# A change to a kernel

A Trainium2 kernel in raw Bass for eight cores. Each change is traced through the code before it is run; then its result is given, and at the end why.

## The inputs

From the reference program:

~~~python
kernel_name = 'mk_seq_preln_d1_jaxref_1024_941ef7'
def setup_inputs(seed: int = 0):
    np.random.seed(seed)
    _w = jnp.asarray
    def _L0_attn_setup():
        import jax, jax.numpy as jnp
        import numpy as np
        INF_APPROX = 1e+30
        ROTARY_BASE = 10000.0
        D_HEAD = 128
        def _rope(x, base=ROTARY_BASE):
            _, length, _, width = x.shape
            half = width // 2
            positions = jnp.arange(length, dtype=x.dtype)
            dims = jnp.arange(half, dtype=x.dtype)
            ang_freqs = jnp.power(base, -dims / half)
            radians = positions[:, None] * ang_freqs[None, :]
            cos = jnp.cos(radians)[None, :, None, :]
            sin = jnp.sin(radians)[None, :, None, :]
            even, odd = jnp.split(x, 2, axis=-1)
            return jnp.concatenate([even * cos - odd * sin, even * sin + odd * cos], axis=-1)
        key = jax.random.key(seed)
        k1, k2, k3, k4, k5 = jax.random.split(key, 5)
        B, T, M, H, D = (2, 4096, 1024, 8, 128)
        n_layer = 24
        x = jax.random.normal(k1, (B, T, M), dtype=jnp.float32)
        std_qkv = M ** (-0.5)
        std_o = (M * 2 * n_layer) ** (-0.5)
        w_aq = jnp.zeros((M, H, D), dtype=jnp.float32)
        w_ak = std_qkv * jax.random.normal(k3, (M, H, D), dtype=jnp.float32)
        w_av = std_qkv * jax.random.normal(k4, (M, H, D), dtype=jnp.float32)
        w_ao = std_o * jax.random.normal(k5, (H, D, M), dtype=jnp.float32)
        return {'x': x, 'w_aq': w_aq, 'w_ak': w_ak, 'w_av': w_av, 'w_ao': w_ao}
    _L0_attn_in = _L0_attn_setup()
    def _L0_ffn_setup():
        import jax, jax.numpy as jnp
        import numpy as np
        D, H, E, K, S = (1024, 2048, 8, 2, 1)
        B, L = (4, 2048)
        key = jax.random.key(seed)
        ks = jax.random.split(key, 9)
        std = 0.02
        return {'x': jax.random.normal(ks[0], (B, L, D), dtype=jnp.float32), 'router_w': jax.random.normal(ks[1], (E, D), dtype=jnp.float32) * std, 'experts_bias': jnp.zeros((E,), dtype=jnp.float32), 'w1': jax.random.normal(ks[2], (E, D, H), dtype=jnp.float32) * std, 'w3': jax.random.normal(ks[3], (E, D, H), dtype=jnp.float32) * std, 'w2': jax.random.normal(ks[4], (E, H, D), dtype=jnp.float32) * std, 'sw1': jax.random.normal(ks[5], (S, D, H), dtype=jnp.float32) * std, 'sw3': jax.random.normal(ks[6], (S, D, H), dtype=jnp.float32) * std, 'sw2': jax.random.normal(ks[7], (S, H, D), dtype=jnp.float32) * std}
    _L0_ffn_in = _L0_ffn_setup()
    _d = {
        "L0_attn_x": _L0_attn_in["x"],
        "L0_attn_w_aq": _L0_attn_in["w_aq"],
        "L0_attn_w_ak": _L0_attn_in["w_ak"],
        "L0_attn_w_av": _L0_attn_in["w_av"],
        "L0_attn_w_ao": _L0_attn_in["w_ao"],
        "L0_ffn_router_w": _L0_ffn_in["router_w"],
        "L0_ffn_experts_bias": _L0_ffn_in["experts_bias"],
        "L0_ffn_w1": _L0_ffn_in["w1"],
        "L0_ffn_w3": _L0_ffn_in["w3"],
        "L0_ffn_w2": _L0_ffn_in["w2"],
        "L0_ffn_sw1": _L0_ffn_in["sw1"],
        "L0_ffn_sw3": _L0_ffn_in["sw3"],
        "L0_ffn_sw2": _L0_ffn_in["sw2"],
    }
    _x0 = _d["L0_attn_x"]
    _d["L0_attn_x"] = jax.random.normal(jax.random.fold_in(jax.random.key(seed), 1), (8, 2048, 1024), dtype=_x0.dtype)
    del _x0
    return _d
~~~

## The kernel

This version passes the check below. Parts that the changes do not touch are left out, as marked.

~~~python
import numpy as np
import ml_dtypes
import concourse.bass as bass
import concourse.mybir as mybir
from concourse.bass_utils import run_bass_kernel_spmd
from contextlib import ExitStack
F32 = mybir.dt.float32
BF16 = mybir.dt.bfloat16
I32 = mybir.dt.int32
AF = mybir.ActivationFunctionType
ALU = mybir.AluOpType
AX = mybir.AxisListType
T = 2048
DM = 1024
NH = 8
DH = 128
NE = 8
HF = 2048
KC = DM // 128
NTT = T // 128
NB = 39
NSH = NTT
NBLK = NSH + NB
NEG = -1e30
EPS = 1e-5
VP = 130
XR = 10
SKIP = 8192
def host_consts():
# ... lines 30 to 37 left out
    ident = np.eye(128)
    tri = np.where(r[:, None] > r[None, :], NEG, 0.0)
    rot = np.zeros((128, 128))
    rot[r[:64], r[:64] + 64] = -1.0
    rot[r[:64] + 64, r[:64]] = 1.0
    before = np.where(r[:, None] < r[None, :], 1.0, 0.0)
    cb = np.concatenate([ident, tri, rot.T, before, np.ones((128, 128))], 1).astype(ml_dtypes.bfloat16)
    row = np.concatenate([8.0 - np.arange(8), 128.0 * np.arange(16), np.arange(NB)])
    cf = np.concatenate([np.tile(row, (128, 1)), np.arange(2)[None, :] * 128 + r[:, None],
                         np.arange(8)[None, :] * 128 + r[:, None], np.full((128, 1), -0.5),
                         np.full((128, 1), 0.5)], 1).astype(np.float32)
    ci = (np.arange(NTT)[None, :] * 128 + r[:, None]).astype(np.int32)
    tb0 = np.zeros((NB * 128, 2), dtype=np.int32)
    tb0[:, 0] = T + np.tile(r, NB)
    return {"c_csn": csn, "c_b": np.ascontiguousarray(cb), "c_f": np.ascontiguousarray(cf),
            "c_i": np.ascontiguousarray(ci), "c_tb": tb0,
            "c_zf": np.zeros((128, DM), dtype=np.float32),
            "c_zb": np.zeros((128, DM), dtype=ml_dtypes.bfloat16)}
NCF = 8 + 16 + NB + 2 + 8 + 2
def build_nc():
    nc = bass.Bass("TRN2", target_bir_lowering=False)
    def inp(name, shape, dt):
        return nc.dram_tensor(name, shape, dt, kind="ExternalInput").ap()
    x_d = inp("x", [T, DM], F32)
    wq_d = inp("wq", [128, 8192], F32)
    wk_d = inp("wk", [128, 8192], F32)
    wv_d = inp("wv", [128, 8192], F32)
    wo_d = inp("wo", [128, 8192], F32)
    rw_d = inp("rw", [128, 64], F32)
    eb_d = inp("eb", [NE], F32)
    w13_d = inp("w13", [(NE + 1) * 2 * 128, 16384], F32)
    w2_d = inp("w2", [(NE + 1) * 8 * 128, 2048], F32)
    csn_d = inp("c_csn", [128, 2 * T], F32)
    cb_d = inp("c_b", [128, 640], BF16)
    cf_d = inp("c_f", [128, NCF], F32)
    ci_d = inp("c_i", [128, NTT], I32)
    tb0_d = inp("c_tb", [NB * 128, 2], I32)
    zf_d = inp("c_zf", [128, DM], F32)
    zb_d = inp("c_zb", [128, DM], BF16)
    out_d = nc.dram_tensor("out", [T + 128, DM], F32, kind="ExternalOutput").ap()
    w13b_d = nc.dram_tensor("w13b", [(NE - 1) * 2 * 128, 16384], BF16).ap()
    xn2_d = nc.dram_tensor("xn2", [T + 128, DM], BF16).ap()
    tb_d = nc.dram_tensor("tb", [NB * 128, 2], I32).ap()
    def sb(name, n, dt=BF16):
        return nc.alloc_sbuf_tensor(name, [128, n], dt)
    w13 = sb("w13s", 32768)
    w2v = sb("w2v", NTT * NH * VP)
    ot = sb("ot", 8 * T)
    wvo = sb("wvo", 8192)
    al = sb("al", 21504)
    xr_t = sb("xr", 3 * DM, F32)
    xn_t = sb("xn", 2 * DM)
    cb = sb("cb", 640)
    cf = sb("cf", NCF, F32)
    rwT = sb("rwT", 64)
    bias_rep = sb("bias_rep", 8, F32)
    stat = sb("stat", 4 * 12, F32)
    mv = sb("mv", 4 * 2, F32)
    lnp = sb("lnp", 4 * 3, F32)
    mxs = sb("mxs", 8, F32)
    negm = sb("negm", 2, F32)
    rl = sb("rl", 8, F32)
    lg = sb("lg", 128, F32)
    ci = sb("ci", NTT, I32)
    wvo_f = wvo[:, :].bitcast(F32)
    wvo_i = wvo[:, :].bitcast(I32)
    r_c, r_oh1, r_oh2 = (wvo_f[:, i * 128:(i + 1) * 128] for i in range(3))
    r_m = wvo_f[:, 384:480]
    r_e = wvo_f[:, 480:512]
    r_b = wvo_f[:, 512:512 + NB * 3]
    r_sel = wvo[:, 1280:1408]
    slot_i = wvo_i[:, 704:736]
    pk = wvo_i[:, 736:800]
    idx13 = wvo_i[:, 800:800 + NB * 2]
    idx2 = wvo_i[:, 960:960 + NB * 8]
    tbl = wvo_i[:, 1280:1280 + NB * 2]
    identb, trimask, rotm = cb[:, 0:128], cb[:, 128:256], cb[:, 256:384]
    beforem, onesm = cb[:, 384:512], cb[:, 512:640]
    w8 = cf[:, 0:8]
    thr = cf[:, 8:24]
    iob = cf[:, 24:24 + NB]
    pcol13 = cf[:, 24 + NB:26 + NB]
    pcol2 = cf[:, 26 + NB:34 + NB]
    mhalf = cf[:, 34 + NB:35 + NB]
    phalf = cf[:, 35 + NB:36 + NB]
    wq_s = w13[:, 0:8192]
    wk_s = w13[:, 8192:16384]
    xnT = w13[:, 16384:32768]
    va = w2v[:, :].rearrange("p (t h c) -> p t h c", t=NTT, h=NH)
    w2_s = w2v[:, 0:16384]
    def qk_s(h, which):
        o = (h % 2) * 4096 + which * 2048
        return al[:, o:o + 2048]
# ... lines 131 to 133 left out
    qb = [al[:, 14336 + i * 512:14336 + (i + 1) * 512] for i in range(2)]
    sq = [al[:, 15360 + i * 512:15360 + (i + 1) * 512] for i in range(2)]
    obf = [al[:, 16384 + i * 512:16384 + (i + 1) * 512] for i in range(2)]
    alf = al[:, :].bitcast(F32)
    t1a = [alf[:, 8704 + i * 512:8704 + (i + 1) * 512] for i in range(2)]
    t1b = [alf[:, 9728 + i * 512:9728 + (i + 1) * 512] for i in range(2)]
    xn2T = [al[:, i * 1024:(i + 1) * 1024] for i in range(XR)]
    eo = [al[:, 10240 + i * 512:10240 + (i + 1) * 512] for i in range(4)]
    eoT = [al[:, 12288 + i * 2048:12288 + (i + 1) * 2048] for i in range(2)]
    slu = [al[:, 16384 + i * 512:16384 + (i + 1) * 512] for i in range(2)]
    yt = [alf[:, 8704 + i * 1024:8704 + (i + 1) * 1024] for i in range(2)]
    xr = [xr_t[:, i * DM:(i + 1) * DM] for i in range(3)]
    xn = [xn_t[:, i * DM:(i + 1) * DM] for i in range(2)]
    otf = ot[:, :].bitcast(F32)
    xl = [otf[:, i * DM:(i + 1) * DM] for i in range(8)]
    def xs_of(g):
        return xl[g % 8] if g < NTT else xr[g % 3]
    xrb = xr_t[:, :].bitcast(BF16)
    xgT = [xrb[:, i * 1024:(i + 1) * 1024] for i in range(2)]
    yt3 = yt + [xr[2]]
    def yt_of(n):
        return yt[n % 2] if n < NSH else yt3[(n - NSH) % 3]
    def yt_free(n):
        return n - 1 if n < NSH + 2 else n - 2
    ps = [nc.alloc_psum_tensor(f"ps{i}", [128, 512], F32).ap() for i in range(8)]
    psb = [p[:, :].bitcast(BF16) for p in ps]
    stack = ExitStack()
    nc._ch_stack = stack
    def sem(name):
        return stack.enter_context(nc.semaphore(name))
    ld_c = sem("ld_c")
    ld_ci = sem("ld_ci")
    ld_xl = [sem(f"ld_xl{i}") for i in range(8)]
    ld_w = [sem(f"ld_w{i}") for i in range(3)]
    ld_wo = sem("ld_wo")
    ld_tab = sem("ld_tab")
    ld_x = [sem(f"ld_x{i}") for i in range(3)]
    init_d = sem("init_d")
    st_x2 = [sem(f"st_x2{i}") for i in range(3)]
    st_xn = [sem(f"st_xn{i}") for i in range(2)]
    precast = sem("precast")
    ls13 = [sem(f"ls13_{i}") for i in range(4)]
    ls2 = [sem(f"ls2_{i}") for i in range(8)]
    l13 = [sem(f"l13_{i}") for i in range(2)]
    st_w = [sem(f"st_w{i}") for i in range(2)]
    cp_w = sem("cp_w")
    l2 = [sem(f"l2_{i}") for i in range(8)]
    ld_xg = [sem(f"ld_xg{i}") for i in range(2)]
    acc_y = sem("acc_y")
    sc_tb = sem("sc_tb")
    ld_tb = sem("ld_tb")
    vone = sem("vone")
    ln_st = sem("ln_st")
    ln_ag = sem("ln_ag")
    ln_pl = sem("ln_pl")
    xn_act = sem("xn_act")
    ln_tp = sem("ln_tp")
    ln_te = sem("ln_te")
    v_pe = sem("v_pe")
    v_evd = sem("v_evd")
    v_eva = sem("v_eva")
    pj_pe = sem("pj_pe")
    rp_qb = sem("rp_qb")
    rp_rot = sem("rp_rot")
    rp_cos = sem("rp_cos")
    rp_sin = sem("rp_sin")
    rp_out = sem("rp_out")
    sq_pl = sem("sq_pl")
    nm_pe = sem("nm_pe")
    mx_dve = sem("mx_dve")
    ng_pl = sem("ng_pl")
    sc_pe = sem("sc_pe")
    ex_act = sem("ex_act")
    pv_pe = sem("pv_pe")
    rl_dve = sem("rl_dve")
    o_ev = sem("o_ev")
    ot_pe = sem("ot_pe")
    ot_ev = sem("ot_ev")
    wo_pe = sem("wo_pe")
    x2_dve = sem("x2_dve")
    lg_pe = sem("lg_pe")
    lg_ev = sem("lg_ev")
    rt = sem("rt")
    rt_act = sem("rt_act")
    rt_pe = sem("rt_pe")
    a_pe = sem("a_pe")
    si_act = sem("si_act")
    eo_dve = sem("eo_dve")
    tp_pe = sem("tp_pe")
    te_dve = sem("te_dve")
    w2f_pe = sem("w2f_pe")
    y_act = sem("y_act")
    y_dve = sem("y_dve")
    xt_pe = sem("xt_pe")
    xt_act = sem("xt_act")
    RT_SEL = 15
    RT_SLOT = 37
    RT_IDX = 54
    def steps(h):
        s = 0
        for qc in range(4):
            for kt in range(4 * qc + 4):
                yield s, qc, kt
                s += 1
    QSTART = (0, 4, 12, 24)
    def sp_prog(e):
        e.dma_start(out=cb[:, :], in_=cb_d).then_inc(ld_c, 16)
        e.dma_start(out=cf[:, :], in_=cf_d).then_inc(ld_c, 16)
        for tt in range(NTT):
            if tt >= 8:
                e.wait_ge(xn_act, tt - 7)
            e.dma_start(out=xl[tt % 8], in_=x_d[tt * 128:(tt + 1) * 128, :]).then_inc(ld_xl[tt % 8], 16)
        e.dma_start(out=ci[:, :], in_=ci_d).then_inc(ld_ci, 16)
        e.dma_start(out=bias_rep[:, :],
                    in_=eb_d.rearrange("(a b) -> a b", a=1).broadcast_to([128, 8])).then_inc(ld_ci, 16)
        for g in range(NTT, NTT + 3):
            e.dma_start(out=xr[g % 3], in_=x_d[(g - 16) * 128:(g - 15) * 128, :]).then_inc(ld_x[g % 3], 16)
        e.dma_start(out=tb_d, in_=tb0_d).then_inc(init_d, 16)
        e.dma_start(out=xn2_d[T:T + 128, :], in_=zb_d).then_inc(init_d, 16)
        e.dma_start(out=out_d[T:T + 128, :], in_=zf_d).then_inc(init_d, 16)
        for tt in range(NTT):
            g = NTT + tt
            e.wait_ge(x2_dve, 2 * tt + 2)
            e.dma_start(out=out_d[tt * 128:(tt + 1) * 128, :], in_=xr[g % 3]).then_inc(st_x2[g % 3], 16)
            e.wait_ge(xn_act, g + 1)
            e.dma_start(out=xn2_d[tt * 128:(tt + 1) * 128, :], in_=xn[tt % 2]).then_inc(st_xn[tt % 2], 16)
            if tt + 3 < NTT:
                e.wait_ge(st_x2[g % 3], 16 * (tt // 3 + 1))
                e.dma_start(out=xr[g % 3], in_=x_d[(tt + 3) * 128:(tt + 4) * 128, :]).then_inc(ld_x[g % 3], 16)
        e.wait_ge(sc_tb, 16 * 32)
        e.dma_start(out=tbl[:, :].rearrange("p (b c) -> p b c", c=2),
                    in_=tb_d.rearrange("(b p) c -> p b c", p=128)).then_inc(ld_tb, 16)
        for i in range(3):
            e.wait_ge(st_x2[i], 16 * len(range((i - 16) % 3, 16, 3)))
        e.wait_ge(init_d, 48)
        e.wait_ge(acc_y, 16 * NBLK)
    def pool_ln(e, g):
        p = lnp[:, (g % 4) * 3:(g % 4) * 3 + 3]
        m = mv[:, (g % 4) * 2:(g % 4) * 2 + 2]
        e.wait_ge(ln_ag, g + 1)
        if g >= 4:
            e.wait_ge(xn_act, g - 3)
        e.tensor_scalar_add(p[:, 0:1], m[:, 1:2], EPS).then_inc(ln_pl, 1)
        e.wait_ge(ln_pl, 3 * g + 1)
        e.tensor_tensor(p[:, 1:2], p[:, 0:1], mhalf, ALU.pow).then_inc(ln_pl, 1)
        e.wait_ge(ln_pl, 3 * g + 2)
        e.tensor_scalar(p[:, 2:3], m[:, 0:1], p[:, 1:2], -1.0, ALU.mult, ALU.mult).then_inc(ln_pl, 1)
    def pool_rope(e, r):
        h, which, ts = r // 8, (r % 8) // 4, r % 4
        dst = qk_s(h, which)[:, ts * 512:(ts + 1) * 512]
        e.wait_ge(rp_cos, r + 1)
        e.wait_ge(rp_sin, r + 1)
        e.tensor_add(dst, t1a[r % 2], t1b[r % 2]).then_inc(rp_out, 1)
        e.wait_ge(rp_out, r + 1)
        if r >= 2:
            e.wait_ge(nm_pe, r - 1)
        e.tensor_mul(sq[r % 2], dst, dst).then_inc(sq_pl, 1)
    def pool_bound(e, h):
        nm = negm[:, h % 2:h % 2 + 1]
        e.wait_ge(mx_dve, 2 * h + 2)
        if h >= 2:
            e.wait_ge(ex_act, 40 * (h - 1))
        e.tensor_mul(mxs[:, 2:3], mxs[:, 0:1], mxs[:, 1:2]).then_inc(ng_pl, 1)
        e.wait_ge(ng_pl, 4 * h + 1)
        e.tensor_scalar_add(mxs[:, 3:4], mxs[:, 2:3], 1e-30).then_inc(ng_pl, 1)
        e.wait_ge(ng_pl, 4 * h + 2)
        e.tensor_tensor(mxs[:, 4:5], mxs[:, 3:4], phalf, ALU.pow).then_inc(ng_pl, 1)
        e.wait_ge(ng_pl, 4 * h + 3)
        e.tensor_scalar_mul(nm, mxs[:, 4:5], -1.02 / DH).then_inc(ng_pl, 1)
    def pool_precast(e, i):
        e.dma_start(out=w13b_d[(i - 4) * 64:(i - 3) * 64, :], in_=w13_d[i * 64:(i + 1) * 64, :],
                    max_dma_last_dim=8192).then_inc(precast, 16)
    def pool_acc(e, lim, n):
        e.wait_ge(y_act, n + 1)
        e.wait_ge(y_dve, n + 1)
        if n > 0:
            e.wait_ge(acc_y, 16 * n)
        if n < NSH:
            g = NTT + n
            e.wait_ge(st_x2[g % 3], 16 * (n // 3 + 1))
            e.dma_start(out=out_d[n * 128:(n + 1) * 128, :], in_=yt_of(n),
                        accum_op=ALU.add).then_inc(acc_y, 16)
        else:
            b = n - NSH
            if b == 0:
                e.wait_ge(init_d, 48)
            e.indirect_dma_start(out=out_d, out_offset=bass.IndirectOffsetOnAxis(ap=tbl[:, 2 * b:2 * b + 1], axis=0),
                                 in_=yt_of(n), in_offset=None, bounds_check=lim, oob_is_err=True,
                                 compute_op=ALU.add).then_inc(acc_y, 16)
    def pool_g13(e, lim, b, k):
        e.wait_ge(a_pe, 4 * (NSH + b - 1) + 2 * k + 2)
        e.indirect_dma_start(out=w13[:, k * 16384:(k + 1) * 16384], out_offset=None, in_=w13b_d,
                             in_offset=bass.IndirectOffsetOnAxis(ap=idx13[:, 2 * b + k:2 * b + k + 1], axis=0),
                             bounds_check=lim, oob_is_err=False).then_inc(l13[k], 16)
    def pool_stage(e, c):
        e.wait_ge(wo_pe, 32)
        e.dma_start(out=ot[:, c * 8192:(c + 1) * 8192], in_=w13_d[0:128, c * 8192:(c + 1) * 8192],
                    max_dma_last_dim=8192).then_inc(st_w[c], 16)
    def pool_w2first(e, j):
        e.wait_ge(w2f_pe, 8 * (NSH - 1) + j + 1)
        e.dma_start(out=w2_s[:, j * 2048:(j + 1) * 2048],
                    in_=w2_d[j * 128:(j + 1) * 128, :]).then_inc(l2[j], 16)
    def pool_g2(e, lim, b, j):
        e.wait_ge(w2f_pe, 8 * (NSH + b - 1) + j + 1)
        e.indirect_dma_start(out=w2_s[:, j * 2048:(j + 1) * 2048], out_offset=None, in_=w2_d[0:NE * 1024, :],
                             in_offset=bass.IndirectOffsetOnAxis(ap=idx2[:, 8 * b + j:8 * b + j + 1], axis=0),
                             bounds_check=lim, oob_is_err=False).then_inc(l2[j], 16)
    def pool_xg(e, lim, b):
        if b >= 2:
            e.wait_ge(xt_pe, b - 1)
        e.indirect_dma_start(out=xn[b % 2], out_offset=None, in_=xn2_d,
                             in_offset=bass.IndirectOffsetOnAxis(ap=tbl[:, 2 * b:2 * b + 1], axis=0),
                             bounds_check=lim, oob_is_err=True).then_inc(ld_xg[b % 2], 16)
    def pool_prog(e):
        limt = e.to_reg(T + 127)
        lims = e.to_reg(NB * 128 - 1)
        lim13 = e.to_reg((NE - 1) * 256 - 1)
        lim2 = e.to_reg(NE * 1024 - 1)
        e.dma_start(out=wvo[:, :], in_=wv_d, max_dma_last_dim=8192).then_inc(ld_w[0], 16)
        e.dma_start(out=wq_s, in_=wq_d, max_dma_last_dim=8192).then_inc(ld_w[1], 16)
        e.dma_start(out=wk_s, in_=wk_d, max_dma_last_dim=8192).then_inc(ld_w[2], 16)
        e.dma_start(out=al[:, 8192:12288], in_=csn_d, max_dma_last_dim=8192).then_inc(ld_tab, 16)
        e.dma_start(out=rwT[:, :], in_=rw_d).then_inc(ld_tab, 16)
        e.memset(va[:, :, :, 128:129], 1.0).then_inc(vone, 1)
        e.wait_ge(ld_c, 32)
        npc = 4
        for g in range(NTT):
            pool_ln(e, g)
            if g in (7, 11, 15):
                pool_precast(e, npc)
                npc += 1
        for r in range(64):
# ... lines 366 to 371 left out
            if r == 7:
                e.wait_ge(v_pe, 32)
                e.dma_start(out=wvo[:, :], in_=wo_d, max_dma_last_dim=8192).then_inc(ld_wo, 16)
        e.wait_ge(pj_pe, 64)
        for c in range(4):
            i = NE * 2 + c // 2
            e.dma_start(out=w13[:, c * 8192:(c + 1) * 8192],
                        in_=w13_d[i * 128:(i + 1) * 128, (c % 2) * 8192:(c % 2 + 1) * 8192],
                        max_dma_last_dim=8192).then_inc(ls13[c], 16)
        e.wait_ge(pv_pe, 320)
        for j in range(8):
            i = NE * 8 + j
            e.dma_start(out=w2_s[:, j * 2048:(j + 1) * 2048],
                        in_=w2_d[i * 128:(i + 1) * 128, :]).then_inc(ls2[j], 16)
        pool_ln(e, 16)
        pool_ln(e, 17)
        for n in range(NSH):
            if 2 * n + 2 < NTT:
                pool_ln(e, 16 + 2 * n + 2)
            if n >= 1:
                pool_acc(e, limt, n - 1)
            if 2 * n + 3 < NTT:
                pool_ln(e, 16 + 2 * n + 3)
            if npc < NE * 4:
                pool_precast(e, npc)
                npc += 1
            if n == 10:
                e.wait_ge(init_d, 48)
                e.wait_ge(rt, RT_SLOT)
            if 10 <= n < 14:
                for i in range(8 * (n - 10), 8 * (n - 9)):
                    e.indirect_dma_start(
                        out=tb_d, out_offset=bass.IndirectOffsetOnAxis(ap=slot_i[:, i:i + 1], axis=0),
                        in_=pk[:, 2 * i:2 * i + 2], in_offset=None,
                        bounds_check=lims, oob_is_err=True).then_inc(sc_tb, 16)
            if n == 14:
                e.wait_ge(ld_tb, 16)
                e.wait_ge(st_xn[0], 128)
                e.wait_ge(st_xn[1], 128)
                e.wait_ge(ln_tp, 32)
                pool_xg(e, limt, 0)
                pool_xg(e, limt, 1)
            if n in (9, 11):
                pool_stage(e, (n - 9) // 2)
            if n == NSH - 1:
                for c in (2, 3):
                    e.wait_ge(a_pe, 4 * n + c + 1)
                    e.dma_start(out=w13[:, c * 8192:(c + 1) * 8192],
                                in_=w13_d[128:256, (c % 2) * 8192:(c % 2 + 1) * 8192],
                                max_dma_last_dim=8192).then_inc(l13[1], 16)
        for n in range(NSH, NBLK):
            b = n - NSH
            e.wait_ge(a_pe, 4 * n + 1)
            if b > 1:
                pool_g2(e, lim2, b - 1, 6)
                pool_g2(e, lim2, b - 1, 7)
            if b == 0:
                for j in range(8):
                    pool_w2first(e, j)
                e.wait_ge(rt, RT_IDX)
                e.wait_ge(precast, 16 * 28)
            if b + 1 < NB:
                pool_g13(e, lim13, b + 1, 0)
            if b > 0:
                for j in range(3):
                    pool_g2(e, lim2, b, j)
            pool_acc(e, limt, n - 1)
            e.wait_ge(a_pe, 4 * n + 3)
            if b + 2 < NB:
                pool_xg(e, limt, b + 2)
            if b > 0:
                for j in range(3, 6):
                    pool_g2(e, lim2, b, j)
            if b + 1 < NB:
                pool_g13(e, lim13, b + 1, 1)
        pool_g2(e, lim2, NB - 1, 6)
        pool_g2(e, lim2, NB - 1, 7)
        pool_acc(e, limt, NBLK - 1)
    def pe_proj(e, r, k0, k1):
        h, which, ts = r // 8, (r % 8) // 4, r % 4
        w = wq_s if which == 0 else wk_s
        if k0 == 0:
            if r >= 2:
                e.wait_ge(rp_cos, r - 1)
                e.wait_ge(rp_qb, r - 1)
            else:
                e.wait_ge(v_evd, 16)
                e.wait_ge(v_eva, 16)
                e.wait_ge(ln_te, 16)
            e.wait_ge(ld_w[1 + which], 16)
        for kc in range(k0, k1):
            mm = e.matmul(ps[r % 2], w[:, kc * 1024 + h * 128:kc * 1024 + (h + 1) * 128],
                          xnT[:, kc * T + ts * 512:kc * T + ts * 512 + 512], start=kc == 0, stop=kc == KC - 1)
            if kc == KC - 1:
                mm.then_inc(pj_pe, 1)
    def pe_rot(e, r, n_ot):
        e.wait_ge(rp_qb, r + 1)
        if r > 0:
            e.wait_ge(rp_sin, r)
        if n_ot > 0:
            e.wait_ge(ot_ev, n_ot)
        e.matmul(ps[2], rotm, qb[r % 2], start=True, stop=True).then_inc(rp_rot, 1)
    def pe_nrm(e, r):
        e.wait_ge(sq_pl, r + 1)
        if r % 4 == 0 and r > 0:
            e.wait_ge(mx_dve, r // 4)
        e.matmul(ps[3], onesm, sq[r % 2], start=r % 4 == 0, stop=r % 4 == 3).then_inc(nm_pe, 1)
# ... lines 479 to 505 left out
    def pe_ot(e, i, n_rot):
        e.wait_ge(o_ev, 2 * i + 2)
        e.wait_ge(rp_sin, n_rot)
        if i > 0:
            e.wait_ge(ot_ev, i)
        for q in range(4):
            mm = e.transpose(psb[2][:, q * 128:(q + 1) * 128], obf[i % 2][:, q * 128:(q + 1) * 128], identb)
        mm.then_inc(ot_pe, 1)
    def pe_wo(e, tt, n_c):
        if tt > 0:
            e.wait_ge(x2_dve, 2 * tt)
        if n_c > 0:
            e.wait_ge(y_act, n_c)
            e.wait_ge(y_dve, n_c)
        for hf in range(2):
            for h in range(NH):
                mm = e.matmul(ps[6 + hf], ot[:, h * T + tt * 128:h * T + (tt + 1) * 128],
                              wvo[:, h * 1024 + hf * 512:h * 1024 + (hf + 1) * 512], start=h == 0, stop=h == NH - 1)
            mm.then_inc(wo_pe, 1)
    def pe_lnt(e, g, bank):
        e.wait_ge(xn_act, g + 1)
        for kc in range(KC):
            mm = e.transpose(psb[bank][:, kc * 128:(kc + 1) * 128], xn[g % 2][:, kc * 128:(kc + 1) * 128], identb)
        mm.then_inc(ln_tp, 1)
    def pe_lt(e, tt):
        if tt > 0:
            e.wait_ge(ln_te, 16 + tt)
            e.wait_ge(lg_ev, tt)
        pe_lnt(e, 16 + tt, 3)
    def pe_lg(e, tt):
        e.wait_ge(ln_te, 16 + tt + 1)
        for kc in range(KC):
            mm = e.matmul(ps[3][:, 0:8], xn2T[tt % XR][:, kc * 128:(kc + 1) * 128], rwT[:, kc * 8:(kc + 1) * 8],
                          start=kc == 0, stop=kc == KC - 1)
        mm.then_inc(lg_pe, 1)
    def pe_a(e, n, c):
        cc = 4 * n + c
        if cc >= 2:
            e.wait_ge(si_act, cc - 1)
            e.wait_ge(eo_dve, cc - 1)
        if n < NSH:
            e.wait_ge(ls13[c], 16)
            e.wait_ge(ln_te, 16 + n + 1)
            xs = xn2T[n % XR]
        else:
            b = n - NSH
            if c >= 2:
                e.wait_ge(l13[1], 16 * (b + 2))
            elif b > 0:
                e.wait_ge(l13[0], 16 * b)
            else:
                e.wait_ge(cp_w, 4 * c + 4)
            e.wait_ge(xt_act, b + 1)
            xs = xgT[b % 2]
        for kc in range(KC):
            w = c * 8192 + kc * 1024
            e.matmul(ps[cc % 2], xs[:, kc * 128:(kc + 1) * 128], w13[:, w:w + 512], start=kc == 0, stop=kc == KC - 1)
            mm = e.matmul(ps[4 + cc % 2], xs[:, kc * 128:(kc + 1) * 128], w13[:, w + 512:w + 1024],
                          start=kc == 0, stop=kc == KC - 1)
        mm.then_inc(a_pe, 1)
    def pe_t(e, n, c):
        cc = 4 * n + c
        e.wait_ge(eo_dve, cc + 1)
        if cc > 0:
            e.wait_ge(te_dve, cc)
        for q in range(4):
            mm = e.transpose(psb[2][:, q * 128:(q + 1) * 128], eo[cc % 4][:, q * 128:(q + 1) * 128], identb)
        mm.then_inc(tp_pe, 1)
    def pe_c(e, n, n_wo):
        e.wait_ge(te_dve, 4 * n + 4)
        e.wait_ge(x2_dve, 2 * n_wo)
        if n > 0:
            e.wait_ge(y_act, n)
            e.wait_ge(y_dve, n)
        for hc in range(16):
            if hc % 2 == 0:
                if n < NSH:
                    e.wait_ge(ls2[hc // 2], 16)
                else:
                    e.wait_ge(l2[hc // 2], 16 * (n - NSH + 1))
            for hf in range(2):
                w = hc * 1024 + hf * 512
                mm = e.matmul(ps[6 + hf], eoT[n % 2][:, hc * 128:(hc + 1) * 128], w2_s[:, w:w + 512],
                              start=hc == 0, stop=hc == 15)
            if hc % 2 == 1:
                mm.then_inc(w2f_pe, 1)
    def pe_xt(e, b):
        e.wait_ge(ld_xg[b % 2], 16 * (b // 2 + 1))
        if b > 0:
            e.wait_ge(xt_act, b)
        for kc in range(KC):
            mm = e.transpose(psb[3][:, kc * 128:(kc + 1) * 128], xn[b % 2][:, kc * 128:(kc + 1) * 128], identb)
        mm.then_inc(xt_pe, 1)
    def pe_rank(e):
        sel3 = r_sel[:, :].rearrange("p (t x) -> p t x", x=8)
        e.wait_ge(rt, RT_SEL)
        e.matmul(ps[3][:, 0:128], beforem, r_sel[:, :], start=True, stop=False, skip_group_check=True)
        for tt in range(NTT - 1):
            m = NTT - 1 - tt
            e.matmul(ps[3][:, (tt + 1) * 8:128], onesm, sel3[:, tt:tt + 1, :].broadcast_to([128, m, 8]),
                     start=False, stop=False, skip_group_check=True)
        for tt in range(NTT):
            mm = e.matmul(ps[3][:, 128:136], onesm, r_sel[:, tt * 8:(tt + 1) * 8], start=False,
                          stop=tt == NTT - 1, skip_group_check=True)
        mm.then_inc(rt_pe, 1)
    def pe_prog(e):
        e.wait_ge(ld_c, 32)
        for tt in range(NTT + 1):
            if tt < NTT:
                if tt >= 2:
                    e.wait_ge(ln_te, tt - 1)
                pe_lnt(e, tt, 2 + tt % 2)
            if tt > 0:
                v = tt - 1
                e.wait_ge(ln_te, v + 1)
                e.wait_ge(ld_w[0], 16)
                if v >= 2:
                    e.wait_ge(v_evd, v - 1)
                    e.wait_ge(v_eva, v - 1)
                for hf in range(2):
                    for kc in range(KC):
# ... lines 627 to 673 left out
        for n in range(NBLK):
# ... lines 675 to 687 left out
            pe_t(e, n, 0)
            if NSH - 1 <= n < NBLK - 1:
                pe_xt(e, n + 1 - NSH)
            if n == 9:
                pe_rank(e)
# ... lines 693 to 705 left out
    def dve_stats(e, g):
        st = stat[:, (g % 4) * 12:(g % 4) * 12 + 12]
        if g < NTT:
            e.wait_ge(ld_xl[g % 8], 16 * (g // 8 + 1))
        else:
            e.wait_ge(x2_dve, 2 * (g - NTT) + 2)
        if g >= 4:
            e.wait_ge(ln_pl, 3 * (g - 3))
        e.bn_stats(st[:, 0:6], xs_of(g)[:, 0:512]).then_inc(ln_st, 1)
        e.bn_stats(st[:, 6:12], xs_of(g)[:, 512:1024]).then_inc(ln_st, 1)
        e.wait_ge(ln_st, 2 * g + 2)
        e.bn_aggr(mv[:, (g % 4) * 2:(g % 4) * 2 + 2], st).then_inc(ln_ag, 1)
    def dve_cos(e, r):
        e.wait_ge(rp_qb, r + 1)
        if r == 0:
            e.wait_ge(ld_tab, 32)
        if r >= 2:
            e.wait_ge(rp_out, r - 1)
        ts = r % 4
        e.tensor_mul(t1a[r % 2], ps[r % 2], cs_s[:, ts * 512:(ts + 1) * 512]).then_inc(rp_cos, 1)
    def dve_sin(e, r):
        ts = r % 4
        e.wait_ge(rp_rot, r + 1)
        if r >= 2:
            e.wait_ge(rp_out, r - 1)
        e.tensor_mul(t1b[r % 2], ps[2], sn_s[:, ts * 512:(ts + 1) * 512]).then_inc(rp_sin, 1)
    def dve_mx(e, r):
        q = r // 4
        e.wait_ge(nm_pe, r + 1)
        if q >= 2:
            e.wait_ge(ng_pl, 4 * (q // 2))
        e.reduce_max(mxs[:, q % 2:q % 2 + 1], ps[3], axis=AX.X).then_inc(mx_dve, 1)
    def dve_oev(e, i):
        h, qc = i // 4, i % 4
        e.wait_ge(pv_pe, 40 * h + QSTART[qc] + 4 * qc + 4)
        if i >= 2:
            e.wait_ge(ot_pe, i - 1)
        for k in range(2):
            o3 = ps[6 + k].rearrange("p (a c) -> p a c", a=2)
            r2 = rl[:, (i % 2) * 4 + 2 * k:(i % 2) * 4 + 2 * k + 2].rearrange("p (a c) -> p a c", c=1)
            e.reciprocal(r2, o3[:, :, 128:129]).then_inc(rl_dve, 1)
            e.wait_ge(rl_dve, 2 * i + k + 1)
            e.tensor_mul(obf[i % 2][:, k * 256:(k + 1) * 256].rearrange("p (a c) -> p a c", a=2), o3[:, :, 0:128],
                         r2.broadcast_to([128, 2, 128])).then_inc(o_ev, 1)
    def dve_otev(e, i):
        h, qc = i // 4, i % 4
        e.wait_ge(ot_pe, i + 1)
        e.tensor_copy(ot[:, h * T + qc * 512:h * T + (qc + 1) * 512], psb[2][:, 0:512]).then_inc(ot_ev, 1)
    def dve_x2(e, tt):
        g = NTT + tt
        e.wait_ge(ld_x[g % 3], 16 * (tt // 3 + 1))
        for hf in range(2):
            e.wait_ge(wo_pe, 2 * tt + hf + 1)
            xs = xr[g % 3][:, hf * 512:(hf + 1) * 512]
            e.tensor_add(xs, xs, ps[6 + hf]).then_inc(x2_dve, 1)
        dve_stats(e, g)
    def dve_lg(e, tt):
        e.wait_ge(lg_pe, tt + 1)
        e.tensor_add(lg[:, tt * 8:(tt + 1) * 8], ps[3][:, 0:8], bias_rep[:, :]).then_inc(lg_ev, 1)
    def dve_mul(e, n, c):
        cc = 4 * n + c
        e.wait_ge(a_pe, cc + 1)
        e.wait_ge(si_act, cc + 1)
        if cc >= 4:
            e.wait_ge(tp_pe, cc - 3)
        e.tensor_mul(eo[cc % 4], ps[4 + cc % 2], slu[cc % 2]).then_inc(eo_dve, 1)
    def dve_tev(e, n, c):
        cc = 4 * n + c
        e.wait_ge(tp_pe, cc + 1)
        if n >= 2:
            e.wait_ge(w2f_pe, 8 * (n - 1))
        e.tensor_copy(eoT[n % 2][:, c * 512:(c + 1) * 512], psb[2][:, 0:512]).then_inc(te_dve, 1)
    def dve_y(e, n):
        e.wait_ge(w2f_pe, 8 * n + 8)
        if n >= 2:
            e.wait_ge(acc_y, 16 * yt_free(n))
        if n < NSH:
            e.tensor_copy(yt_of(n)[:, 512:1024], ps[7]).then_inc(y_dve, 1)
        else:
            b = n - NSH
            e.wait_ge(ld_tb, 16)
            e.tensor_scalar_mul(yt_of(n)[:, 512:1024], ps[7],
                                tbl[:, 2 * b + 1:2 * b + 2].bitcast(F32)).then_inc(y_dve, 1)
    def r3(t, a=0):
        return t[:, a:a + 128].rearrange("p (t x) -> p t x", x=8)
    def rm(i):
        return r_m[:, i * 16:(i + 1) * 16]
    def bc8(t):
        return t.rearrange("p (t o) -> p t o", o=1).broadcast_to([128, 16, 8])
    def bce(t):
        return t.rearrange("p (o x) -> p o x", o=1).broadcast_to([128, 16, 8])
    def dve_route_top(e, rnd, k):
        src = lg if rnd == 0 else r_oh2
        if rnd == 0:
            e.wait_ge(lg_ev, 16)
        else:
            e.wait_ge(rt, k)
        e.tensor_reduce(rm(rnd), r3(src), AX.X, ALU.max).then_inc(rt, 1)
        e.wait_ge(rt, k + 1)
        e.tensor_tensor(r3(r_c), r3(src), bc8(rm(rnd)), ALU.is_equal).then_inc(rt, 1)
        e.wait_ge(rt, k + 2)
        e.tensor_tensor(r3(r_c), r3(r_c), bce(w8), ALU.mult).then_inc(rt, 1)
    def dve_route_hot(e, rnd, k):
        oh = r_oh1 if rnd == 0 else r_oh2
        e.wait_ge(rt, k + 3)
        e.tensor_reduce(rm(2), r3(r_c), AX.X, ALU.max).then_inc(rt, 1)
        e.wait_ge(rt, k + 4)
        e.tensor_scalar_max(rm(2), rm(2), 1.0).then_inc(rt, 1)
        e.wait_ge(rt, k + 5)
        e.tensor_tensor(r3(oh), r3(r_c), bc8(rm(2)), ALU.is_equal).then_inc(rt, 1)
        e.wait_ge(rt, k + 6)
        if rnd == 0:
            e.scalar_tensor_tensor(r_oh2[:, :], r_oh1[:, :], NEG, lg[:, :], ALU.mult, ALU.add).then_inc(rt, 1)
        else:
            e.tensor_sub(rm(3), rm(0), rm(1)).then_inc(rt, 1)
            e.tensor_add(r_sel[:, :], r_oh1[:, :], r_oh2[:, :]).then_inc(rt, 1)
    n8, nb, ca, cb8 = (r_e[:, i * 8:(i + 1) * 8] for i in range(4))
    ea, eb2, sk = (r_b[:, i * NB:(i + 1) * NB] for i in range(3))
    def dve_route_pack(e):
        k = RT_SEL
        e.wait_ge(rt_pe, 1)
        e.wait_ge(rt_act, 2)
        pk4 = pk[:, :].rearrange("p (t k c) -> p t k c", t=16, k=2)
        pkf = pk[:, :].bitcast(F32).rearrange("p (t k c) -> p t k c", t=16, k=2)
        e.tensor_copy(n8, ps[3][:, 128:136]).then_inc(rt, 1)
        e.tensor_copy(pk4[:, :, 0, 0], ci[:, :]).then_inc(rt, 1)
        e.tensor_copy(pk4[:, :, 1, 0], ci[:, :]).then_inc(rt, 1)
        e.tensor_copy(pkf[:, :, 0, 1], rm(4)).then_inc(rt, 1)
        e.tensor_copy(pkf[:, :, 1, 1], rm(5)).then_inc(rt, 1)
        e.wait_ge(rt, k + 5)
        e.tensor_tensor(r_c[:, :].rearrange("p (x j) -> p x j", j=16),
                        n8.rearrange("p (x o) -> p x o", o=1).broadcast_to([128, 8, 16]),
                        thr.rearrange("p (o j) -> p o j", o=1).broadcast_to([128, 8, 16]), ALU.is_gt).then_inc(rt, 1)
        e.wait_ge(rt, k + 6)
        e.tensor_reduce(nb, r_c[:, :].rearrange("p (x j) -> p x j", j=16), AX.X, ALU.add).then_inc(rt, 1)
        e.wait_ge(rt, k + 7)
        e.tensor_scalar_max(nb[:, 0:1], nb[:, 0:1], 1.0).then_inc(rt, 1)
    def dve_route_cum(e):
        k = RT_SEL + 8
        for sh, src, dst in ((1, nb, ca), (2, ca, cb8), (4, cb8, ca)):
            e.wait_ge(rt, k)
            e.tensor_copy(dst[:, 0:sh], src[:, 0:sh]).then_inc(rt, 1)
            e.tensor_add(dst[:, sh:8], src[:, sh:8], src[:, 0:8 - sh]).then_inc(rt, 1)
            k += 2
    def dve_route_slot(e):
        k = RT_SEL + 14
        sl2 = slot_i[:, :].rearrange("p (t k) -> p t k", k=2)
        e.wait_ge(rt, k)
        e.tensor_sub(cb8, ca, nb).then_inc(rt, 1)
        e.wait_ge(rt, k + 1)
        e.scalar_tensor_tensor(r3(r_c), bce(cb8), 128.0, ps[3][:, 0:128].rearrange("p (t x) -> p t x", x=8),
                               ALU.mult, ALU.add).then_inc(rt, 1)
        e.wait_ge(rt, k + 2)
        e.tensor_mul(r_oh1[:, :], r_oh1[:, :], r_c[:, :]).then_inc(rt, 1)
        e.tensor_mul(r_oh2[:, :], r_oh2[:, :], r_c[:, :]).then_inc(rt, 1)
        e.wait_ge(rt, k + 4)
        e.tensor_reduce(rm(0), r3(r_oh1), AX.X, ALU.add).then_inc(rt, 1)
        e.tensor_reduce(rm(1), r3(r_oh2), AX.X, ALU.add).then_inc(rt, 1)
        e.wait_ge(rt, k + 6)
        e.tensor_copy(sl2[:, :, 0], rm(0)).then_inc(rt, 1)
        e.tensor_copy(sl2[:, :, 1], rm(1)).then_inc(rt, 1)
    def dve_route_blk(e):
        k = RT_SLOT
        e.tensor_scalar(ea, iob, ca[:, 0:1], None, ALU.is_ge).then_inc(rt, 1)
        k += 1
        for x in range(1, 8):
            src, dst = (ea, eb2) if x % 2 else (eb2, ea)
            e.wait_ge(rt, k)
            e.scalar_tensor_tensor(dst, iob, ca[:, x:x + 1], src, ALU.is_ge, ALU.add).then_inc(rt, 1)
            k += 1
        e.wait_ge(rt, k)
        e.tensor_scalar_min(ea, eb2, 7.0).then_inc(rt, 1)
    def dve_route_idx(e):
        k = RT_SLOT + 9
        e.wait_ge(rt, k)
        e.memset(sk[:, 0:1], 0.0).then_inc(rt, 1)
        e.tensor_tensor(sk[:, 1:NB], ea[:, 1:NB], ea[:, 0:NB - 1], ALU.is_equal).then_inc(rt, 1)
        k += 2
# ... lines 884 to 894 left out
    def dve_unstage(e, c, q0):
        e.wait_ge(a_pe, 4 * (NSH - 1) + c + 1)
        e.wait_ge(st_w[c], 16)
        for q in range(q0, q0 + 2):
            o = c * 8192 + q * 2048
            e.tensor_copy(w13[:, o:o + 2048], ot[:, o:o + 2048]).then_inc(cp_w, 1)
    def dve_prog(e):
        for tt in range(3):
# ... lines 903 to 918 left out
        for h in range(NH):
            for s, qc, kt in steps(h):
                if kt == 4 * qc + 3:
                    dve_oev(e, 4 * h + qc)
                if h + 1 < NH:
# ... lines 924 to 928 left out
                    if s in (21, 33):
                        dve_mx(e, r0 + (3 if s == 21 else 7))
                if (s == 2 and h > 0) or s in (7, 16, 28):
                    dve_otev(e, n_ot)
# ... lines 933 to 939 left out
        for n in range(NBLK):
# ... lines 941 to 949 left out
            if n == 10:
                dve_route_slot(e)
            if n == NSH - 1:
                dve_unstage(e, 0, 0)
            dve_mul(e, n, 1)
            if n > 0:
                dve_y(e, n - 1)
            dve_tev(e, n, 0)
            if n == NSH - 1:
                dve_unstage(e, 0, 2)
            if n == 8:
# ... lines 961 to 964 left out
            dve_tev(e, n, 1)
            if n == NSH - 1:
                dve_unstage(e, 1, 0)
            if 2 * n + 3 < NTT:
# ... lines 969 to 978 left out
            dve_tev(e, n, 2)
            if n == NSH - 1:
                dve_unstage(e, 1, 2)
            if n == 8:
# ... lines 983 to 987 left out
    def act_apply(e, g):
        p = lnp[:, (g % 4) * 3:(g % 4) * 3 + 3]
        e.wait_ge(ln_pl, 3 * g + 3)
        if g >= 2:
            e.wait_ge(ln_tp, g - 1)
        if g >= NTT + 2:
            e.wait_ge(st_xn[g % 2], 16 * ((g - NTT) // 2))
        e.activation(xn[g % 2], xs_of(g), AF.Identity, bias=p[:, 2:3], scale=p[:, 1:2]).then_inc(xn_act, 1)
    def act_lte(e, tt):
        e.wait_ge(ln_tp, 16 + tt + 1)
        if tt >= XR:
            e.wait_ge(a_pe, 4 * (tt - XR) + 4)
        e.activation(xn2T[tt % XR], psb[3], AF.Copy).then_inc(ln_te, 1)
    def act_qb(e, r):
        e.wait_ge(pj_pe, r + 1)
        if r >= 2:
            e.wait_ge(rp_rot, r - 1)
        e.activation(qb[r % 2], ps[r % 2], AF.Copy).then_inc(rp_qb, 1)
    def act_exp(e, h, s, qc, kt):
        k = 40 * h + s
        c0 = 128 * max(kt - 4 * qc, 0)
        if s == 0:
            e.wait_ge(ng_pl, 4 * h + 4)
        e.wait_ge(sc_pe, k + 1)
        if k >= 4:
            e.wait_ge(pv_pe, k - 3)
        e.activation(pt[k % 4][:, c0:512], ps[4 + k % 2][:, c0:512], AF.Exp, bias=negm[:, h % 2:h % 2 + 1],
                     scale=1.0 / DH).then_inc(ex_act, 1)
    def act_silu(e, n, c):
        cc = 4 * n + c
        e.wait_ge(a_pe, cc + 1)
        if cc >= 2:
            e.wait_ge(eo_dve, cc - 1)
        e.activation(slu[cc % 2], ps[cc % 2], AF.Silu).then_inc(si_act, 1)
    def act_y(e, n):
        e.wait_ge(w2f_pe, 8 * n + 8)
        if n >= 2:
            e.wait_ge(acc_y, 16 * yt_free(n))
        if n < NSH:
            e.activation(yt_of(n)[:, 0:512], ps[6], AF.Copy).then_inc(y_act, 1)
        else:
            b = n - NSH
            e.wait_ge(ld_tb, 16)
            e.activation(yt_of(n)[:, 0:512], ps[6], AF.Copy,
                         scale=tbl[:, 2 * b + 1:2 * b + 2].bitcast(F32)).then_inc(y_act, 1)
    def act_prog(e):
# ... lines 1034 to 1057 left out
        for n in range(NBLK):
# ... lines 1059 to 1064 left out
            if n > 0:
                act_y(e, n - 1)
            if NSH - 1 <= n < NBLK - 1:
                b = n + 1 - NSH
                e.wait_ge(xt_pe, b + 1)
                e.activation(xgT[b % 2], psb[3], AF.Copy).then_inc(xt_act, 1)
# ... lines 1071 to 1090 left out
def kernel(L0_attn_x, L0_attn_w_aq, L0_attn_w_ak, L0_attn_w_av, L0_attn_w_ao,
# ... lines 1092 to 1096 left out
    def f32(a):
        return np.asarray(a, dtype=np.float32)
    def rows(w, n):
        return np.ascontiguousarray(f32(w).reshape(n, 128, -1).transpose(1, 0, 2).reshape(128, -1))
# ... lines 1101 to 1106 left out
    eb = np.ascontiguousarray(f32(L0_ffn_experts_bias))
    w1 = np.concatenate([f32(L0_ffn_w1), f32(L0_ffn_sw1)], axis=0).reshape(NE + 1, 8, 128, 4, 512)
    w3 = np.concatenate([f32(L0_ffn_w3), f32(L0_ffn_sw3)], axis=0).reshape(NE + 1, 8, 128, 4, 512)
    w13 = np.stack([w1, w3], axis=4).transpose(0, 3, 2, 1, 4, 5).reshape(NE + 1, 2, 2, 128, 8192)
    w13 = np.ascontiguousarray(w13.transpose(0, 1, 3, 2, 4)).reshape(-1, 16384)
    w2 = np.concatenate([f32(L0_ffn_w2), f32(L0_ffn_sw2)], axis=0).reshape(NE + 1, 8, 2, 128, 1024)
    w2 = np.ascontiguousarray(w2.transpose(0, 1, 3, 2, 4)).reshape(-1, 2048)
    if _nc_cache is None:
        _nc_cache = build_nc()
    nc = _nc_cache
    shared = {"wq": wq, "wk": wk, "wv": wv, "wo": wo, "rw": rw, "eb": eb, "w13": w13, "w2": w2, **_consts}
    in_maps = [dict(shared, x=np.ascontiguousarray(x[bi])) for bi in range(8)]
    res = run_bass_kernel_spmd(nc, in_maps, core_ids=list(range(8)))
    return np.stack([np.asarray(r["out"], dtype=np.float32)[:T] for r in res.results], axis=0)
~~~

## The check

Each version is built for the chip and then run in the instruction-level simulator with its race detector on. The run must end, and the outputs must be finite and agree with the reference within bounds. A version can fail by a data race, a semaphore race, a deadlock, NaN or inf, wrong values, a read of memory that it has not written, or a refusal by the build. The simulator fills memory that was never written with NaN and refuses most reads of bytes that still belong to an earlier tile.

## Change 1, to the kernel above

~~~diff
--- before.py
+++ after.py
@@ -76,6 +76,8 @@
     zb_d = inp("c_zb", [128, DM], BF16)
     out_d = nc.dram_tensor("out", [T + 128, DM], F32, kind="ExternalOutput").ap()
     w13b_d = nc.dram_tensor("w13b", [(NE - 1) * 2 * 128, 16384], BF16).ap()
+    w13z_d = nc.dram_tensor("w13z", [128, 16384], BF16).ap()
+    w2z_d = nc.dram_tensor("w2z", [512, 2048], BF16).ap()
     xn2_d = nc.dram_tensor("xn2", [T + 128, DM], BF16).ap()
     tb_d = nc.dram_tensor("tb", [NB * 128, 2], I32).ap()
     def sb(name, n, dt=BF16):
@@ -172,6 +174,10 @@
     st_x2 = [sem(f"st_x2{i}") for i in range(3)]
     st_xn = [sem(f"st_xn{i}") for i in range(2)]
     precast = sem("precast")
+    cast_z13 = sem("cast_z13")
+    cast_z2 = sem("cast_z2")
+    lz13 = sem("lz13")
+    lz2 = [sem(f"lz2_{i}") for i in range(4)]
     ls13 = [sem(f"ls13_{i}") for i in range(4)]
     ls2 = [sem(f"ls2_{i}") for i in range(8)]
     l13 = [sem(f"l13_{i}") for i in range(2)]
@@ -263,6 +269,16 @@
         e.wait_ge(sc_tb, 16 * 32)
         e.dma_start(out=tbl[:, :].rearrange("p (b c) -> p b c", c=2),
                     in_=tb_d.rearrange("(b p) c -> p b c", p=128)).then_inc(ld_tb, 16)
+        e.wait_ge(cast_z13, 32)
+        for c in (2, 3):
+            e.wait_ge(a_pe, 4 * (NSH - 1) + c + 1)
+            e.dma_start(out=w13[:, c * 8192:(c + 1) * 8192],
+                        in_=w13z_d[:, (c % 2) * 8192:(c % 2 + 1) * 8192]).then_inc(lz13, 16)
+        e.wait_ge(cast_z2, 16)
+        for j in range(4, 8):
+            e.wait_ge(w2f_pe, 8 * (NSH - 1) + j + 1)
+            e.dma_start(out=w2_s[:, j * 2048:(j + 1) * 2048],
+                        in_=w2z_d[(j - 4) * 128:(j - 3) * 128, :]).then_inc(lz2[j - 4], 16)
         for i in range(3):
             e.wait_ge(st_x2[i], 16 * len(range((i - 16) % 3, 16, 3)))
         e.wait_ge(init_d, 48)
@@ -303,6 +319,11 @@
     def pool_precast(e, i):
         e.dma_start(out=w13b_d[(i - 4) * 64:(i - 3) * 64, :], in_=w13_d[i * 64:(i + 1) * 64, :],
                     max_dma_last_dim=8192).then_inc(precast, 16)
+    def pool_cast_z13(e, i):
+        e.dma_start(out=w13z_d[i * 64:(i + 1) * 64, :], in_=w13_d[128 + i * 64:128 + (i + 1) * 64, :],
+                    max_dma_last_dim=8192).then_inc(cast_z13, 16)
+    def pool_cast_z2(e):
+        e.dma_start(out=w2z_d[:, :], in_=w2_d[512:1024, :]).then_inc(cast_z2, 16)
     def pool_acc(e, lim, n):
         e.wait_ge(y_act, n + 1)
         e.wait_ge(y_dve, n + 1)
@@ -321,6 +342,8 @@
                                  in_=yt_of(n), in_offset=None, bounds_check=lim, oob_is_err=True,
                                  compute_op=ALU.add).then_inc(acc_y, 16)
     def pool_g13(e, lim, b, k):
+        if b < NE:
+            e.wait_ge(precast, 16 * 4 * b)
         e.wait_ge(a_pe, 4 * (NSH + b - 1) + 2 * k + 2)
         e.indirect_dma_start(out=w13[:, k * 16384:(k + 1) * 16384], out_offset=None, in_=w13b_d,
                              in_offset=bass.IndirectOffsetOnAxis(ap=idx13[:, 2 * b + k:2 * b + k + 1], axis=0),
@@ -411,14 +434,12 @@
                 e.wait_ge(ln_tp, 32)
                 pool_xg(e, limt, 0)
                 pool_xg(e, limt, 1)
+            if n in (3, 5):
+                pool_cast_z13(e, (n - 3) // 2)
+            if n == 7:
+                pool_cast_z2(e)
             if n in (9, 11):
                 pool_stage(e, (n - 9) // 2)
-            if n == NSH - 1:
-                for c in (2, 3):
-                    e.wait_ge(a_pe, 4 * n + c + 1)
-                    e.dma_start(out=w13[:, c * 8192:(c + 1) * 8192],
-                                in_=w13_d[128:256, (c % 2) * 8192:(c % 2 + 1) * 8192],
-                                max_dma_last_dim=8192).then_inc(l13[1], 16)
         for n in range(NSH, NBLK):
             b = n - NSH
             e.wait_ge(a_pe, 4 * n + 1)
@@ -426,10 +447,9 @@
                 pool_g2(e, lim2, b - 1, 6)
                 pool_g2(e, lim2, b - 1, 7)
             if b == 0:
-                for j in range(8):
+                for j in range(4):
                     pool_w2first(e, j)
                 e.wait_ge(rt, RT_IDX)
-                e.wait_ge(precast, 16 * 28)
             if b + 1 < NB:
                 pool_g13(e, lim13, b + 1, 0)
             if b > 0:
@@ -550,7 +570,10 @@
         else:
             b = n - NSH
             if c >= 2:
-                e.wait_ge(l13[1], 16 * (b + 2))
+                if b > 0:
+                    e.wait_ge(l13[1], 16 * b)
+                else:
+                    e.wait_ge(lz13, 32)
             elif b > 0:
                 e.wait_ge(l13[0], 16 * b)
             else:
@@ -581,8 +604,12 @@
             if hc % 2 == 0:
                 if n < NSH:
                     e.wait_ge(ls2[hc // 2], 16)
+                elif hc < 8:
+                    e.wait_ge(l2[hc // 2], 16 * (n - NSH + 1))
+                elif n > NSH:
+                    e.wait_ge(l2[hc // 2], 16 * (n - NSH))
                 else:
-                    e.wait_ge(l2[hc // 2], 16 * (n - NSH + 1))
+                    e.wait_ge(lz2[hc // 2 - 4], 16)
             for hf in range(2):
                 w = hc * 1024 + hf * 512
                 mm = e.matmul(ps[6 + hf], eoT[n % 2][:, hc * 128:(hc + 1) * 128], w2_s[:, w:w + 512],
@@ -839,7 +866,7 @@
         e.wait_ge(rt, k + 6)
         e.tensor_reduce(nb, r_c[:, :].rearrange("p (x j) -> p x j", j=16), AX.X, ALU.add).then_inc(rt, 1)
         e.wait_ge(rt, k + 7)
-        e.tensor_scalar_max(nb[:, 0:1], nb[:, 0:1], 1.0).then_inc(rt, 1)
+        e.tensor_scalar_max(nb, nb, 1.0).then_inc(rt, 1)
     def dve_route_cum(e):
         k = RT_SEL + 8
         for sh, src, dst in ((1, nb, ca), (2, ca, cb8), (4, cb8, ca)):
~~~

### Trace

1. Diff in order.
 - New DRAM `w13z` [128, 16384] and `w2z` [512, 2048], BF16.
 - New semaphores `cast_z13`, `cast_z2`, `lz13`, `lz2[0..3]`.
 - `sp_prog`: after the `tbl` load, loads of `w13` quarters 2, 3 from `w13z_d` and of `w2_s` chunks 4..7 from `w2z_d`.
 - New `pool_cast_z13`, `pool_cast_z2`: FP32 to BF16, DRAM to DRAM.
 - `pool_g13`: `e.wait_ge(precast, 16 * 4 * b)` for b < 8.
 - `pool_prog`: casts at n = 3, 5, 7; the two direct loads at n = 15 go; `pool_w2first` shrinks to j < 4; the wait `precast, 16 * 28` at b = 0 goes.
 - `pe_a`, `pe_c`: new wait values on `l13[1]`, `l2`, `lz13`, `lz2`.
 - `dve_route_pack`: the floor of 1 block now covers all of `nb`.

2. Do the two staging tensors have their bytes before SP reads them? `pool_cast_z13(e, (n - 3) // 2)` runs with i = 0 at n = 3 and i = 1 at n = 5: rows 0..63 come from `w13_d` 128..191, rows 64..127 from 192..255. Those are the old source rows 128..255. Each cast adds 16, and SP waits for 32, the total. `w2z` takes `w2_d` 512..1023, and chunk j = 4 reads `w2z` 0..127, which is `w2_d` 512..639, as `pool_w2first` would. One DMA, wait 16, also the total. The casts are on the Pool queue, where a dtype change is allowed; SP's copies are BF16 to BF16. Both sources are complete before their reads.

3. Can SP overwrite weights still in use? For c = 2 it waits for `a_pe` 4*15+2+1 = 63, for c = 3 for 64: the shared expert's last matmuls on those quarters. For j = 4 it waits for `w2f_pe` 8*15+5 = 125, for j = 7 for 128. `w2f_pe` rises once per chunk after both halves. Each old reader is finished.

4. Does PE wait for the new loads? At n = 16, c = 2 or 3: `lz13` 32, two DMAs of 16, so the total. `pe_c` at n = 16, hc = 8: `lz2[0]` 16; hc = 14: `lz2[3]` 16. One DMA per semaphore. These waits are exact.

5. Counts after the first block. `l13[1]` formerly had 32 before the first gather; now the first increment is `pool_g13` with b = 1, so block 1 waits 16 and block 38 waits 16*38, matching 38 gathers. `l2[0..3]`: one first load, then `pool_g2` for b = 1..38; block 38 waits 16*39, which is met. `l2[4..7]`: only gathers; block 1 waits 16, block 38 waits 16*38, met by the last `pool_g2(e, lim2, NB - 1, 6)` and its neighbours. The counts agree.

6. Are the first gathers ordered after SP's loads of the same bytes? `pool_g13(1, 1)` waits for `a_pe` 4*16+4 = 68; PE reaches 68 only after waiting for `lz13` 32. `pool_g2(1, j)` with j = 4 waits for `w2f_pe` 8*16+5 = 133, which lies behind `lz2[0]`. Successive gathers on one `l13[k]` are also separated through PE. The orders close through PE.

7. Can SP's later position make a cycle? SP waits for `sc_tb` 512, issued by Pool at n = 10..13, then loads `tbl`, then the casts from n = 3..7, then PE counts of n = 15. Pool at b = 0 waits for `a_pe` 65, which needs `cp_w` and `xt_act`, not `lz13`. `pool_w2first` for j < 4 needs `w2f_pe` 121..124. Nothing in Pool's path to those casts waits for SP's new loads. Some PE ordering lines are left out, but the printed dependencies give no cycle.

8. Does the `nb` floor overrun 39 blocks? Total selections are 4096. With no empty expert the blocks are at most floor((4096 + 8*127)/128) = 39. With one empty expert: floor((4096 + 7*127)/128) = 38, plus 1 = 39. More empty experts give no more. `rt` still rises once at that line, so `RT_SLOT` = 37 holds. With every expert owning at least one block, block b has expert at most b: block 0 is expert 0, block 1 is 0 or 1, and so on. The same operand form over 8 columns is legal, as `rm(2)` shows. The floor is what the shortened `precast` waits rely on.

9. Are the rows for expert b exactly 4b casts? `pool_precast(i)` writes `w13b` rows (i-4)*64 onward, i = 4..31. An expert has 256 rows, so expert 1 is casts 4..7 and expert 7 is casts 28..31. Block 1 asks for 64, four casts; block 7 asks for 448, all 28. For b >= 8 Pool has already passed 448. The arithmetic is right if the casts complete in order.

10. Do they? All `precast` increments go to one semaphore, and the printed `pool_precast` has no wait on an earlier cast. Three come at g = 7, 11, 15, and up to one per n in the shared-expert loop; those in the left-out r loop are not visible. No printed line waits on `precast` before `pool_g13(1, 0)`. By then the n loop, which issues casts up to `npc < NE * 4`, has ended, and all 28 have to be issued, since the later wait of 448 needs them. The waits between casts are for other semaphores and show nothing about an earlier cast's completion.
 The Trainium skill (DMA: Bandwidth & Descriptors) states that a DMA's 16 engines finish independently, and that with DMAs in flight sharing a semaphore an intermediate threshold can be passed by a later DMA's early increments. Value 64 can therefore come from casts 5 to 28 while a slice of casts 1..4 is outstanding. The same holds for 128 up to 384. Only 448 names a definite set.

11. Does another line order casts 1..4 before the gather? The removed `e.wait_ge(precast, 16 * 28)` was the line that did, at the total, before any gather of `w13b_d`. `pool_cast_z13` and `cast_z2` have their own semaphores and, as the skill says, two DMAs on the same queue are not ordered. Waits on `a_pe` and `l13` do not involve `precast`. So the wait at b = 1 can be met by different increments.
 A consequence is that the gather through `idx13` may read `w13b_d` rows whose cast is unordered with it, a DRAM race; the ambiguous wait comes before it.

12. Weighing. Steps 2 to 9 close: staging, replaced loads, PE counts and block floor agree. The remaining printed fault is the partial threshold on `precast`, present on every schedule as a missing order even where the casts have in fact long finished. The other waits examined name either a total, an in-order compute count, or a semaphore with one DMA outstanding; this one does not. The DRAM race follows from it and is met after it. The forecast is a semaphore race at `e.wait_ge(precast, 16 * 4 * b)` with b = 1.

Verdict before the run: it fails with a semaphore race (chance of passing: 12 in 100).

### Result

The version passed the check.

## Why change 1 passed

A near version failed with a semaphore race:

~~~text
SemaphoreRace: PE (I-9379) waits for semaphore $128 lz2 >= 16, which can be met by SP (I-179) (incremented it to 16) and also by SP (I-185) (incremented it to 64): on hardware the wait may pass after either.
~~~

From that version to this one:

~~~diff
--- before.py
+++ after.py
@@ -178,5 +178,5 @@
     cast_z2 = sem("cast_z2")
     lz13 = sem("lz13")
-    lz2 = sem("lz2")
+    lz2 = [sem(f"lz2_{i}") for i in range(4)]
     ls13 = [sem(f"ls13_{i}") for i in range(4)]
     ls2 = [sem(f"ls2_{i}") for i in range(8)]
@@ -279,5 +279,5 @@
             e.wait_ge(w2f_pe, 8 * (NSH - 1) + j + 1)
             e.dma_start(out=w2_s[:, j * 2048:(j + 1) * 2048],
-                        in_=w2z_d[(j - 4) * 128:(j - 3) * 128, :]).then_inc(lz2, 16)
+                        in_=w2z_d[(j - 4) * 128:(j - 3) * 128, :]).then_inc(lz2[j - 4], 16)
         for i in range(3):
             e.wait_ge(st_x2[i], 16 * len(range((i - 16) % 3, 16, 3)))
@@ -610,5 +610,5 @@
                     e.wait_ge(l2[hc // 2], 16 * (n - NSH))
                 else:
-                    e.wait_ge(lz2, 16 * (hc // 2 - 3))
+                    e.wait_ge(lz2[hc // 2 - 4], 16)
             for hf in range(2):
                 w = hc * 1024 + hf * 512
~~~

The near version's run shows one place where the change can break. There SP put four loads on one `lz2`, and PE's wait for 16 could be met by the first increment (to 16) or a later one (to 64). This version gives each load its own `lz2[j - 4]`, and `pe_c` waits for `lz2[hc // 2 - 4]` at 16, the total of one DMA.

`precast` still has partial thresholds, yet they are already met for certain. The Trainium skill (DMA: Bandwidth & Descriptors) says every SWDGE DMA posts on all 16 engines, and each increment is a strongly ordered write that lands after that engine's earlier writes. So a completed later Pool DMA vouches for casts ahead of it. `pool_xg(e, limt, 0)` at n = 14 is such a DMA: `pe_xt` waits `ld_xg[0]`, the copy raises `xt_act`, `pe_a` waits for it, and Pool waits for `a_pe` 65 before the first `pool_g13`.

At most one of the 28 casts follows that gather (n = 15), so at least 27 * 16 = 432 has arrived. Thresholds 64 to 384 are below it; 448 is the total. With the floor on `nb`, block b uses an expert no greater than b. That the detector reasons this way is likely; the run shows only the pass.

On a chip. No chip run of this version is shown, and a pass in the simulator leaves that open.

The trace in hindsight. Steps 10 and 11 went wrong. Step 10: "Value 64 can therefore come from casts 5 to 28 while a slice of casts 1..4 is outstanding." Step 11 claimed that no other line orders the casts, since `a_pe` waits "do not involve `precast`". The trace used the rule against partial counts without asking what had already completed when Pool reached the wait. The printed chain was `pool_xg` at n = 14, `ld_xg[0]`, `xt_act`, `a_pe` 65. The same skill page's strongly ordered increment carries that completion back to the earlier casts on all 16 engines. Step 10's "show nothing about an earlier cast's completion" is false for the same reason: between casts `pool_acc` waits for `acc_y` at 16 * n, the full count of accumulates that Pool issued after earlier casts.

Bare issue order on a queue does not show that an earlier write has landed, as step 11 said, but the full count of a later SWDGE DMA does.

Step 12's "present on every schedule as a missing order" falls with it, and so does the DRAM race that step 11 derived. Step 4 was right on `lz2`: "One DMA per semaphore."

To carry over. When a wait for a total becomes a wait for part of a shared DMA semaphore, count which increments a completed later DMA has already made certain. For SWDGE its full count covers earlier writes on all 16 engines; loads still in flight whose increments are not ordered, as on the near version's `lz2`, need one semaphore each or a wait for their total.
